# Raw-Bass two-layer LoRA residual kernel: prologue reordered, first-batch x loads split per chunk, and the A0·A1 Gram product moved to float32r hi/lo stacks

A Trainium2 kernel in raw Bass, reviewed for correctness before it was run.

## The reference

~~~python
import numpy as np
import jax
import jax.numpy as jnp
def _softmax(x, axis=-1):
    return jax.nn.softmax(x, axis=axis)
def _gelu(x):
    return jax.nn.gelu(x, approximate=True)
def _silu(x):
    return jax.nn.silu(x)
def _sigmoid(x):
    return jax.nn.sigmoid(x)
def _layernorm(x, axis=-1, eps=1e-05):
    m = jnp.mean(x, axis=axis, keepdims=True)
    v = jnp.var(x, axis=axis, keepdims=True)
    return (x - m) / jnp.sqrt(v + eps)
def _scatter_add(tgt, idx, src, axis=0):
    return tgt.at[idx].add(src)
def _segment_sum(src, seg, n):
    return jax.ops.segment_sum(src, seg, n)
kernel_name = 'mk_cond_resid_d2_seqx_r2_b44e0b'
def setup_inputs(seed: int=0):
    np.random.seed(seed)
    _w = jnp.asarray
    def _rec_inputs():
        import jax
        import jax.numpy as jnp
        _rk = jax.random.key(seed)
        x = -0.000125 + 0.9999 * jax.random.normal(jax.random.fold_in(_rk, 1), (8, 512, 2048), jnp.float32)
        _lenS = 512 - jax.random.randint(jax.random.fold_in(_rk, 7), (8,), 0, max(1, 512 // 4) + 1, jnp.int32)
        _lenS2 = 512 - jax.random.randint(jax.random.fold_in(_rk, 8), (8,), 0, max(1, 512 // 4) + 1, jnp.int32)
        itok_B_3_7 = jax.random.randint(jax.random.fold_in(_rk, 11), (8,), 3, 8, jnp.int32)
        itok_B_0_15 = jax.random.randint(jax.random.fold_in(_rk, 12), (8,), 0, 16, jnp.int32)
        return (x, itok_B_3_7, itok_B_0_15)
    x, itok_B_3_7, itok_B_0_15 = _rec_inputs()
    def _L0_cond_setup():
        import jax, jax.numpy as jnp
        import numpy as np
        RANK = 16
        ALPHA = 16.0
        SCALING = ALPHA / RANK
        N_ADAPTERS = 8
        IN_F = 2048
        OUT_F = 2048
        BATCH = 4
        SEQ = 1024
        key = jax.random.key(seed)
        kx, ka, kb, ki = jax.random.split(key, 4)
        x = jax.random.normal(kx, (BATCH, SEQ, IN_F), dtype=jnp.float32)
        A = jax.random.normal(ka, (N_ADAPTERS, OUT_F, RANK), dtype=jnp.float32) * 0.02
        B = jax.random.normal(kb, (N_ADAPTERS, RANK, IN_F), dtype=jnp.float32) * 0.02
        adapter_ids = jax.random.randint(ki, (BATCH,), 0, N_ADAPTERS, dtype=jnp.int32)
        return {'x': x, 'A': A, 'B': B, 'adapter_ids': adapter_ids}
    _L0_cond_all = _L0_cond_setup()
    _L0_cond_in = {k: v for k, v in _L0_cond_all.items() if k in ('A', 'B')}
    del _L0_cond_all
    def _L1_cond_setup():
        import jax, jax.numpy as jnp
        import numpy as np
        SCALING = 16.0 / 16
        key = jax.random.key(seed)
        k1, k2, k3, k4, k5 = jax.random.split(key, 5)
        B, S, D_IN, D_OUT, R, N_ADPT = (8, 1024, 2048, 2048, 16, 16)
        x = jax.random.normal(k1, (B, S, D_IN), dtype=jnp.float32)
        adapter_indices = jax.random.randint(k2, (B,), 0, N_ADPT, dtype=jnp.int32)
        W = jax.random.normal(k3, (D_IN, D_OUT), dtype=jnp.float32) * 0.02
        lora_A = jax.random.normal(k4, (N_ADPT, D_IN, R), dtype=jnp.float32) * 0.02
        lora_B = jax.random.normal(k5, (N_ADPT, R, D_OUT), dtype=jnp.float32) * 0.02
        return {'x': x, 'adapter_indices': adapter_indices, 'W': W, 'lora_A': lora_A, 'lora_B': lora_B}
    _L1_cond_all = _L1_cond_setup()
    _L1_cond_in = {k: v for k, v in _L1_cond_all.items() if k in ('W', 'lora_A', 'lora_B')}
    del _L1_cond_all
    return {'x': x, 'itok_B_3_7': itok_B_3_7, 'itok_B_0_15': itok_B_0_15, 'L0_cond_A': _L0_cond_in['A'], 'L0_cond_B': _L0_cond_in['B'], 'L1_cond_W': _L1_cond_in['W'], 'L1_cond_lora_A': _L1_cond_in['lora_A'], 'L1_cond_lora_B': _L1_cond_in['lora_B']}
def reference(x, itok_B_3_7, itok_B_0_15, L0_cond_A, L0_cond_B, L1_cond_W, L1_cond_lora_A, L1_cond_lora_B):
    import jax
    import jax.numpy as jnp
    def _L0_cond_ref(x, A, B, adapter_ids):
        import jax, jax.numpy as jnp
        import numpy as np
        RANK = 16
        ALPHA = 16.0
        SCALING = ALPHA / RANK
        N_ADAPTERS = 8
        IN_F = 2048
        OUT_F = 2048
        BATCH = 4
        SEQ = 1024
        B_sel = B[adapter_ids]
        A_sel = A[adapter_ids]
        Bx = jnp.einsum('bni,bri->bnr', x, B_sel)
        out = jnp.einsum('bnr,bor->bno', Bx, A_sel)
        return out * SCALING
    def _L1_cond_ref(x, adapter_indices, W, lora_A, lora_B):
        import jax, jax.numpy as jnp
        import numpy as np
        SCALING = 16.0 / 16
        base_out = jnp.einsum('bsi,io->bso', x, W)
        A = lora_A[adapter_indices]
        Bm = lora_B[adapter_indices]
        xr = jnp.einsum('bsi,bir->bsr', x, A)
        lora_out = jnp.einsum('bsr,bro->bso', xr, Bm)
        return base_out + lora_out * SCALING
    x = x + _L0_cond_ref(x, L0_cond_A, L0_cond_B, itok_B_3_7)
    x = x + _L1_cond_ref(x, itok_B_0_15, L1_cond_W, L1_cond_lora_A, L1_cond_lora_B)
    return x
_drawn_inputs = setup_inputs
def setup_inputs(seed=0):
    import zlib
    import numpy as np
    out = dict(_drawn_inputs(seed))
    spreads = {}
    factors = {}
    for name, (base, spread) in spreads.items():
        noise = np.random.default_rng([zlib.crc32(name.encode()), seed]).standard_normal(out[name].shape)
        drawn = base * np.exp(spread * noise) if base else spread * noise
        out[name] = jnp.asarray(drawn.astype(out[name].dtype))
    for name, factor in factors.items():
        out[name] = (out[name] * factor).astype(out[name].dtype)
    return out
~~~

## The kernel before

This version passed the check below.

~~~python
from contextlib import ExitStack
import concourse.bass as bass
from concourse import mybir
F32 = mybir.dt.float32
F32R = mybir.dt.float32r
I32 = mybir.dt.int32
ALU = mybir.AluOpType
P = 128
def lora_residual_program(nc, xT, ids0, ids1, A0, A0n, B0, W, A1, B1, yT):
    NB = ids0.shape[1]
    NA0, R, D = A0.shape
    NA1 = B1.shape[0]
    C = D // P
    N = xT.shape[3]
    HALF = C // 2
    REP = P // R
    BANDS = 4
    BAND = P // BANDS
    LEAD = 9
    with ExitStack() as ctx:
        def sb(name, shape, dt=F32):
            return ctx.enter_context(nc.sbuf_tensor(name, shape, dt))
        def pb(name, shape):
            return ctx.enter_context(nc.psum_tensor(name, shape, F32))
        def sem(name):
            return ctx.enter_context(nc.semaphore(name))
        h_hi = [sb(f"h_hi{i}", [P, C, N], F32R) for i in range(2)]
        h_lo = [sb(f"h_lo{i}", [P, C, N], F32R) for i in range(2)]
        w_raw = [sb(f"w_raw{i}", [P, C + 1, P]) for i in range(2)]
        w_hi = [sb(f"w_hi{i}", [P, C + 1, P], F32R) for i in range(2)]
        w_lo = [sb(f"w_lo{i}", [P, C, P], F32R) for i in range(2)]
        xh = [sb(f"xh{i}", [P, 2, N]) for i in range(2)]
        b_raw = sb("b_raw", [P, C, R])
        a1_raw = sb("a1_raw", [P, C, R])
        a0_raw = sb("a0_raw", [P, C, R])
        lr_stk = [sb(f"lr_stk{i}", [P, 2, 2, 2, 2, R], F32R) for i in range(2)]
        a0_rep = [sb(f"a0_rep{i}", [P, 2, REP, R]) for i in range(2)]
        g_stk = sb("g_stk", [P, 2, 2, 2, R], F32R)
        a_raw = [sb(f"a_raw{i}", [P, 2 * P]) for i in range(2)]
        a_stk = [sb(f"a_stk{i}", [P, 2 * P], F32R) for i in range(2)]
        bx_stk = sb("bx_stk", [P, N], F32R)
        xr_stk = sb("xr_stk", [P, N], F32R)
        y_out = [sb(f"y_out{i}", [P, N]) for i in range(2)]
        ids = sb("ids", [1, 2, NB], I32)
        y_ps = [pb(f"y_ps{i}", [P, N]) for i in range(2)]
        hd_ps = pb("hd_ps", [P, 2, N])
        lr_ps = pb("lr_ps", [P, N])
        g_ps = pb("g_ps", [P, R])
        ids_loaded = sem("ids_loaded")
        w_loaded = [sem(f"w_loaded{i}") for i in range(2)]
        x_loaded = [sem(f"x_loaded{i}") for i in range(2)]
        a_loaded = [sem(f"a_loaded{i}") for i in range(2)]
        b_loaded = sem("b_loaded")
        a1_loaded = sem("a1_loaded")
        a0_loaded = sem("a0_loaded")
        y_stored = [sem(f"y_stored{i}") for i in range(2)]
        w_hi_done = sem("w_hi_done")
        w_lo_done = sem("w_lo_done")
        main_done = sem("main_done")
        y_hi_added = sem("y_hi_added")
        y_done = sem("y_done")
        a0_rep_done = sem("a0_rep_done")
        lr_hi_done = sem("lr_hi_done")
        x_hi_done = sem("x_hi_done")
        prep_mm_done = sem("prep_mm_done")
        a_hi_done = sem("a_hi_done")
        a_lo_done = sem("a_lo_done")
        x_joined = sem("x_joined")
        hd_done = sem("hd_done")
        h_added = sem("h_added")
        h_hi_done = sem("h_hi_done")
        lo_done = sem("lo_done")
        g_hi_done = sem("g_hi_done")
        g_lo_done = sem("g_lo_done")
        bx_hi_done = sem("bx_hi_done")
        bx_lo_done = sem("bx_lo_done")
        bx_done = sem("bx_done")
        xr_done = sem("xr_done")
        xr_hi_done = sem("xr_hi_done")
        xr_lo_done = sem("xr_lo_done")
        xr_stacked = sem("xr_stacked")
        lr_zeroed = sem("lr_zeroed")
        g_zeroed = sem("g_zeroed")
        block = ctx.enter_context(nc.Block())
        def two(chunk):
            return bass.ds(chunk, 2)
        @block.sync
        def _(sp):
            sp.dma_start(ids[:, 0, :], ids0).then_inc(ids_loaded, 16)
            sp.dma_start(ids[:, 1, :], ids1).then_inc(ids_loaded, 16)
            sp.wait_ge(ids_loaded, 32)
            def id0(b):
                return sp.value_load(ids[0:1, 0, bass.ds(b, 1)], min_val=0, max_val=NA0 - 1)
            def id1(b):
                return sp.value_load(ids[0:1, 1, bass.ds(b, 1)], min_val=0, max_val=NA1 - 1)
            def rows_rep(dst, src):
                return dst, src.unsqueeze(0).broadcast_to([REP, R, src.shape[-1]])
            def load_w(b, j, u, a1, first=False):
                if not first:
                    sp.wait_ge(w_lo_done, b * C + j - 1)
                sp.dma_start(w_raw[u][:, 0:C, :], W[bass.ds(j, 1), :, :, :].rearrange("a p c n -> (a p) c n")
                             ).then_inc(w_loaded[u], 16)
                dst, src = rows_rep(w_raw[u][:, C, :], B1[bass.ds(a1, 1), :, bass.ds(j * P, P)]
                                    .rearrange("a r n -> (a r) n"))
                sp.dma_start(dst, src).then_inc(w_loaded[u], 16)
            def load_x(bp, j, u, first=False):
                if not first:
                    sp.wait_ge(lo_done, bp * C + j - 1)
                sp.dma_start(xh[u][:, :, :], xT[bass.ds(bp * HALF + j, 1), :, :, :]
                             .rearrange("a p c n -> (a p) c n")).then_inc(x_loaded[u], 16)
            def load_a(bp, k, u, a0, first=False):
                if not first:
                    sp.wait_ge(a_lo_done, bp * HALF + k - 1)
                dst, src = rows_rep(a_raw[u][:, :], A0[bass.ds(a0, 1), :, bass.ds(k * 2 * P, 2 * P)]
                                    .rearrange("a r n -> (a r) n"))
                sp.dma_start(dst, src).then_inc(a_loaded[u], 16)
            def load_low_rank(bp, a0, a1, first=False):
                if not first:
                    sp.wait_ge(prep_mm_done, bp * HALF)
                for dst, src, a, loaded in ((b_raw, B0, a0, b_loaded), (a1_raw, A1, a1, a1_loaded),
                                            (a0_raw, A0n, a0, a0_loaded)):
                    sp.dma_start(dst[:, :, :], src[bass.ds(a, 1), :, :, :].rearrange("a p c r -> (a p) c r")
                                 ).then_inc(loaded, 16)
            def store_y(s, u):
                sp.wait_ge(y_done, s + 1)
                sp.dma_start(yT[bass.ds(s, 1), :, :].rearrange("a p n -> (a p) n"), y_out[u][:, :]
                             ).then_inc(y_stored[u], 16)
            for u in range(2):
                sp.sem_inc(y_stored[u], 1)
            a0, a1 = id0(0), id1(0)
            load_low_rank(0, a0, a1, first=True)
            for u in range(2):
                load_x(0, u, u, first=True)
            with sp.Fori(1, HALF // 2) as jj:
                for u in range(2):
                    load_x(0, 2 * jj + u, u)
            for u in range(2):
                load_w(0, u, u, a1, first=True)
            for u in range(2):
                load_a(0, u, u, a0, first=True)
            with sp.Fori(1, HALF // 2) as kk:
                for u in range(2):
                    load_a(0, 2 * kk + u, u, a0)
            def batch(b, prep=True, first=False):
                a1_now = id1(b)
                if prep:
                    a0, a1 = id0(b + 1), id1(b + 1)
                    load_low_rank(b + 1, a0, a1)
                def slot(jj, u, kind):
                    j = 2 * jj + u
                    if not (first and isinstance(j, int) and j < 2):
                        load_w(b, j, u, a1_now)
                    if kind == "x":
                        load_x(b + 1, j, u)
                    elif kind == "h":
                        load_a(b + 1, j - HALF, u, a0)
                    if not (first and isinstance(j, int) and j < 3):
                        store_y(b * C + j - 3, 1 - u)
                ahead = 2 if first else 0
                for jj in range(ahead):
                    for u in range(2):
                        slot(jj, u, "x")
                if prep:
                    with sp.Fori(ahead, HALF // 2) as jj:
                        for u in range(2):
                            slot(jj, u, "x")
                    with sp.Fori(HALF // 2, HALF) as jj:
                        for u in range(2):
                            slot(jj, u, "h")
                else:
                    with sp.Fori(0, HALF) as jj:
                        for u in range(2):
                            slot(jj, u, None)
            batch(0, first=True)
            with sp.Fori(1, NB - 1) as b:
                batch(b)
            batch(NB - 1, prep=False)
            for s in range(NB * C - 3, NB * C):
                store_y(s, s % 2)
            for u in range(2):
                sp.wait_ge(y_stored[u], 16 * (NB * C // 2) + 1)
        @block.scalar
        def _(act):
            def split_w(s, u, first=False):
                act.wait_ge(w_loaded[u], (s - u) * 16 + 32)
                if not first:
                    act.wait_ge(main_done, s)
                act.copy(w_hi[u][:, :, :], w_raw[u][:, :, :]).then_inc(w_hi_done, 1)
            def x_step(bp, par, j, u, first=False):
                if not first:
                    act.wait_ge(prep_mm_done, bp * HALF + j - 1)
                for which, (raw, loaded) in enumerate(((b_raw, b_loaded), (a1_raw, a1_loaded))):
                    act.wait_ge(loaded, bp * 16 + 16)
                    last = act.copy(lr_stk[u][:, :, which, :, 0, :],
                                    raw[:, two(2 * j), :].unsqueeze(2).broadcast_to([P, 2, 2, R]))
                last.then_inc(lr_hi_done, 1)
                act.wait_ge(a0_loaded, bp * 16 + 16)
                act.copy(a0_rep[u][:, :, :, :],
                         a0_raw[:, two(2 * j), :].unsqueeze(2).broadcast_to([P, 2, REP, R])
                         ).then_inc(a0_rep_done, 1)
                act.wait_ge(x_loaded[u], (bp * HALF + j - u) * 8 + 16)
                act.copy(h_hi[par][:, two(2 * j), :], xh[u][:, :, :]).then_inc(x_hi_done, 1)
            def bx_split(bp):
                act.wait_ge(prep_mm_done, (bp + 1) * HALF)
                act.copy(bx_stk[0:P // 2, :], lr_ps[0:P // 2, :]).then_inc(bx_hi_done, 1)
                act.copy(g_stk[:, 1, :, 0, :], g_ps[:, :].unsqueeze(1).broadcast_to([P, 2, R])
                         ).then_inc(g_hi_done, 1)
                act.wait_ge(bx_lo_done, bp + 1)
                act.copy(bx_stk[P // 2:P, :], bx_stk[0:P // 2, :].bitcast(F32)).then_inc(bx_done, 1)
            def a_split(bp, j, u, first=False):
                n = bp * HALF + j - HALF
                act.wait_ge(a_loaded[u], (n - u) * 8 + 16)
                if not first:
                    act.wait_ge(hd_done, n - 1)
                act.copy(a_stk[u][:, :], a_raw[u][:, :]).then_inc(a_hi_done, 1)
            def h_split(bp, par, j, u):
                k = j - HALF
                act.wait_ge(h_added, bp * HALF + k + 1)
                act.copy(h_hi[par][:, two(2 * k), :], xh[u][:, :, :]).then_inc(h_hi_done, 1)
            def xr_split(b):
                act.wait_ge(xr_done, b + 1)
                act.copy(xr_stk[P // 2:P, :], lr_ps[P // 2:P, :]).then_inc(xr_hi_done, 1)
                act.wait_ge(xr_lo_done, b + 1)
                act.copy(xr_stk[0:P // 2, :], xr_stk[P // 2:P, :].bitcast(F32)).then_inc(xr_stacked, 1)
            for u in range(2):
                x_step(0, 0, u, u, first=True)
            with act.Fori(1, HALF // 2) as jj:
                for u in range(2):
                    x_step(0, 0, 2 * jj + u, u)
            for u in range(2):
                split_w(u, u, first=True)
            bx_split(0)
            for u in range(2):
                a_split(0, HALF + u, u, first=True)
                h_split(0, 0, HALF + u, u)
            xr_split(0)
            with act.Fori(HALF // 2 + 1, HALF) as jj:
                for u in range(2):
                    a_split(0, 2 * jj + u, u)
                    h_split(0, 0, 2 * jj + u, u)
            def batch(b, par, prep=True, first=False):
                def x_slot(j, u, w_split=True):
                    if w_split:
                        split_w(b * C + j + 1, 1 - u)
                    x_step(b + 1, 1 - par, j, u)
                if not first:
                    xr_split(b)
                    if prep:
                        act.wait_ge(xr_lo_done, b + 1)
                if not prep:
                    split_w(b * C + 1, 1)
                    with act.Fori(1, HALF) as jj:
                        for u in range(2):
                            split_w(b * C + 2 * jj + u, u)
                    return
                if first:
                    x_slot(0, 0, w_split=False)
                    x_slot(1, 1)
                with act.Fori(1 if first else 0, HALF // 2) as jj:
                    for u in range(2):
                        x_slot(2 * jj + u, u)
                bx_split(b + 1)
                with act.Fori(HALF // 2, HALF) as jj:
                    for u in range(2):
                        j = 2 * jj + u
                        a_split(b + 1, j, u)
                        split_w(b * C + j + 1, 1 - u)
                        h_split(b + 1, 1 - par, j, u)
            batch(0, 0, first=True)
            batch(1, 1)
            with act.Fori(1, NB // 2 - 1) as pair:
                for par in range(2):
                    batch(2 * pair + par, par)
            batch(NB - 2, 0)
            batch(NB - 1, 1, prep=False)
        @block.vector
        def _(dve):
            def split_w(s, u):
                dve.wait_ge(w_hi_done, s + 1)
                dve.tensor_tensor(w_hi[u][P // 2:P, C, :], w_raw[u][P // 2:P, C, :],
                                  w_hi[u][P // 2:P, C, :].bitcast(F32), ALU.subtract)
                dve.tensor_tensor(w_lo[u][:, :, :], w_raw[u][:, 0:C, :],
                                  w_hi[u][:, 0:C, :].bitcast(F32), ALU.subtract).then_inc(w_lo_done, 1)
            def x_step(bp, par, j, u):
                dve.wait_ge(lr_hi_done, bp * HALF + j + 1)
                for which, raw in enumerate((b_raw, a1_raw)):
                    dve.tensor_tensor(lr_stk[u][:, :, which, :, 1, :],
                                      raw[:, two(2 * j), :].unsqueeze(2).broadcast_to([P, 2, 2, R]),
                                      lr_stk[u][:, :, which, :, 0, :].bitcast(F32), ALU.subtract)
                dve.wait_ge(x_hi_done, bp * HALF + j + 1)
                dve.tensor_tensor(h_lo[par][:, two(2 * j), :], xh[u][:, :, :],
                                  h_hi[par][:, two(2 * j), :].bitcast(F32), ALU.subtract).then_inc(lo_done, 1)
            def bx_split(bp):
                dve.wait_ge(bx_hi_done, bp + 1)
                dve.tensor_tensor(bx_stk[BAND:2 * BAND, :], lr_ps[BAND:2 * BAND, :],
                                  bx_stk[BAND:2 * BAND, :].bitcast(F32), ALU.subtract).then_inc(bx_lo_done, 1)
                dve.wait_ge(g_hi_done, bp + 1)
                dve.tensor_tensor(g_stk[P // 2:P, 1, :, 0, :],
                                  g_ps[P // 2:P, :].unsqueeze(1).broadcast_to([P // 2, 2, R]),
                                  g_stk[P // 2:P, 1, :, 0, :].bitcast(F32), ALU.subtract).then_inc(g_lo_done, 1)
                dve.wait_ge(g_lo_done, bp + 1)
                dve.memset(g_ps[:, :], 0.0)
            def join_x(bp, par, j, u):
                k = j - HALF
                dve.wait_ge(lo_done, bp * C + HALF)
                dve.tensor_tensor(xh[u][:, :, :], h_hi[par][:, two(2 * k), :].bitcast(F32),
                                  h_lo[par][:, two(2 * k), :].bitcast(F32), ALU.add).then_inc(x_joined, 1)
            def a_split(bp, j, u):
                dve.wait_ge(a_hi_done, bp * HALF + j - HALF + 1)
                dve.tensor_tensor(a_stk[u][P // 2:P, :], a_raw[u][P // 2:P, :],
                                  a_stk[u][P // 2:P, :].bitcast(F32), ALU.subtract).then_inc(a_lo_done, 1)
            def h_split(bp, par, j, u):
                k = j - HALF
                n = bp * HALF + k
                dve.wait_ge(x_joined, n + 1)
                dve.wait_ge(hd_done, n + 1)
                dve.tensor_tensor(xh[u][:, :, :], hd_ps[:, :, :], xh[u][:, :, :], ALU.add).then_inc(h_added, 1)
                dve.wait_ge(h_hi_done, n + 1)
                dve.tensor_tensor(h_lo[par][:, two(2 * k), :], xh[u][:, :, :],
                                  h_hi[par][:, two(2 * k), :].bitcast(F32), ALU.subtract).then_inc(lo_done, 1)
            def xr_split(b):
                dve.wait_ge(xr_hi_done, b + 1)
                dve.tensor_tensor(xr_stk[3 * BAND:P, :], lr_ps[3 * BAND:P, :],
                                  xr_stk[3 * BAND:P, :].bitcast(F32), ALU.subtract).then_inc(xr_lo_done, 1)
                dve.wait_ge(xr_lo_done, b + 1)
                dve.memset(lr_ps[:, :], 0.0).then_inc(lr_zeroed, 1)
            def finish_y(b, par, j, u):
                s = b * C + j
                dve.wait_ge(main_done, s + 2)
                dve.wait_ge(y_stored[u], (s - u) * 8 + 1)
                one = bass.ds(j, 1)
                dve.tensor_tensor(y_out[u][:, :], y_ps[u][:, :],
                                  h_hi[par][:, one, :].rearrange("p a n -> p (a n)").bitcast(F32),
                                  ALU.add).then_inc(y_hi_added, 1)
                dve.wait_ge(y_hi_added, s + 1)
                dve.tensor_tensor(y_out[u][:, :], y_out[u][:, :],
                                  h_lo[par][:, one, :].rearrange("p a n -> p (a n)").bitcast(F32),
                                  ALU.add).then_inc(y_done, 1)
            dve.memset(g_ps[:, :], 0.0)
            dve.memset(lr_ps[:, :], 0.0).then_inc(lr_zeroed, 1)
            dve.memset(g_stk[:, :, :, :, :].bitcast(F32), 0.0).then_inc(g_zeroed, 1)
            for u in range(2):
                x_step(0, 0, u, u)
            with dve.Fori(1, HALF // 2) as jj:
                for u in range(2):
                    x_step(0, 0, 2 * jj + u, u)
            for u in range(2):
                split_w(u, u)
            bx_split(0)
            for u in range(2):
                a_split(0, HALF + u, u)
                join_x(0, 0, HALF + u, u)
                h_split(0, 0, HALF + u, u)
            xr_split(0)
            with dve.Fori(HALF // 2 + 1, HALF) as jj:
                for u in range(2):
                    j = 2 * jj + u
                    a_split(0, j, u)
                    join_x(0, 0, j, u)
                    h_split(0, 0, j, u)
            def batch(b, par, prep=True, first=False):
                def x_slot(j, u, w_split=True):
                    if w_split:
                        split_w(b * C + j + 1, 1 - u)
                    x_step(b + 1, 1 - par, j, u)
                    finish_y(b, par, j, u)
                if not first:
                    xr_split(b)
                if not prep:
                    with dve.Fori(0, HALF - 1) as jj:
                        for u in range(2):
                            j = 2 * jj + u
                            split_w(b * C + j + 1, 1 - u)
                            finish_y(b, par, j, u)
                    split_w(b * C + C - 1, 1)
                    for j in range(C - 2, C):
                        finish_y(b, par, j, j % 2)
                    return
                if first:
                    x_slot(0, 0, w_split=False)
                    x_slot(1, 1)
                with dve.Fori(1 if first else 0, HALF // 2) as jj:
                    for u in range(2):
                        x_slot(2 * jj + u, u)
                bx_split(b + 1)
                with dve.Fori(HALF // 2, HALF) as jj:
                    for u in range(2):
                        j = 2 * jj + u
                        a_split(b + 1, j, u)
                        join_x(b + 1, 1 - par, j, u)
                        split_w(b * C + j + 1, 1 - u)
                        h_split(b + 1, 1 - par, j, u)
                        finish_y(b, par, j, u)
            batch(0, 0, first=True)
            batch(1, 1)
            with dve.Fori(1, NB // 2 - 1) as pair:
                for par in range(2):
                    batch(2 * pair + par, par)
            batch(NB - 2, 0)
            batch(NB - 1, 1, prep=False)
        @block.tensor
        def _(pe):
            def low_rank_in(bp, par, j, u):
                pe.wait_ge(lr_zeroed, bp + 1)
                pe.wait_ge(lo_done, bp * C + j + 1)
                for c in range(2):
                    cols = lr_stk[u][:, c, :, :, :, :].rearrange("p w d s r -> p (w d s r)")
                    for x in (h_hi[par], h_lo[par]):
                        pe.matmul(lr_ps[:, :], cols,
                                  x[:, bass.ds(2 * j + c, 1), :].rearrange("p a n -> p (a n)"),
                                  start=False, stop=False, skip_group_check=True)
                pe.wait_ge(a0_rep_done, bp * HALF + j + 1)
                for c in range(2):
                    last = pe.matmul(g_ps[:, :], a0_rep[u][:, c, :, :].rearrange("p a r -> p (a r)"),
                                     a1_raw[:, bass.ds(2 * j + c, 1), :].rearrange("p a r -> p (a r)"),
                                     start=False, stop=False, skip_group_check=True)
                last.then_inc(prep_mm_done, 1)
            def low_rank_join(bp):
                pe.wait_ge(bx_done, bp + 1)
                pe.wait_ge(g_lo_done, bp + 1)
                pe.matmul(lr_ps[:, :], g_stk[:, :, :, :, :].rearrange("p w d s r -> p (w d s r)"), bx_stk[:, :],
                          start=False, stop=True, skip_group_check=True).then_inc(xr_done, 1)
            def h_delta(bp, j, u, first=False):
                n = bp * HALF + j - HALF
                pe.wait_ge(bx_done, bp + 1)
                pe.wait_ge(a_lo_done, n + 1)
                if not first:
                    pe.wait_ge(h_added, n)
                for c in range(2):
                    last = pe.matmul(hd_ps[:, c, :], a_stk[u][:, c * P:(c + 1) * P], bx_stk[:, :],
                                     start=True, stop=True)
                last.then_inc(hd_done, 1)
            def main(b, par, j, u, chunks):
                for c in chunks:
                    if c == 0:
                        pe.wait_ge(w_lo_done, b * C + j + 1)
                    for w, h in ((w_hi, h_hi), (w_hi, h_lo), (w_lo, h_hi)):
                        pe.matmul(y_ps[u][:, :], w[u][:, c, :], h[par][:, c, :],
                                  start=(c == 0 and w is w_hi and h is h_hi), stop=False)
            def low_rank_out(b, u):
                pe.wait_ge(xr_stacked, b + 1)
                pe.matmul(y_ps[u][:, :], w_hi[u][:, C, :], xr_stk[:, :], start=False, stop=True
                          ).then_inc(main_done, 1)
            def slot(b, par, j, u):
                pe.wait_ge(lo_done, (b + 1) * C - 1)
                main(b, par, j, u, range(C - 2))
                pe.wait_ge(lo_done, (b + 1) * C)
                main(b, par, j, u, range(C - 2, C))
                low_rank_out(b, u)
            def batch(b, par, prep=True, first=False):
                if not prep:
                    with pe.Fori(0, HALF) as jj:
                        for u in range(2):
                            slot(b, par, 2 * jj + u, u)
                    return
                if first:
                    for done, steps in ((2, (0, 1)), (3, (2, 3))):
                        slot(b, par, done, done % 2)
                        for j in steps:
                            low_rank_in(b + 1, 1 - par, j, j % 2)
                with pe.Fori(2 if first else 0, HALF // 2) as jj:
                    for u in range(2):
                        slot(b, par, 2 * jj + u, u)
                        low_rank_in(b + 1, 1 - par, 2 * jj + u, u)
                with pe.Fori(HALF // 2, HALF) as jj:
                    for u in range(2):
                        j = 2 * jj + u
                        main(b, par, j, u, range(LEAD))
                        h_delta(b + 1, j, u)
                        main(b, par, j, u, range(LEAD, C))
                        low_rank_out(b, u)
                low_rank_join(b + 1)
            pe.sem_inc(main_done, 1)
            with pe.Fori(0, HALF // 2) as jj:
                for u in range(2):
                    low_rank_in(0, 0, 2 * jj + u, u)
            low_rank_join(0)
            h_delta(0, HALF, 0, first=True)
            for k in range(HALF):
                if k + 1 < HALF:
                    h_delta(0, HALF + k + 1, (k + 1) % 2)
                pe.wait_ge(lo_done, HALF + k + 1)
                for u in range(2):
                    main(0, 0, u, u, (2 * k, 2 * k + 1))
            for u in range(2):
                low_rank_out(0, u)
            batch(0, 0, first=True)
            batch(1, 1)
            with pe.Fori(1, NB // 2 - 1) as pair:
                for par in range(2):
                    batch(2 * pair + par, par)
            batch(NB - 2, 0)
            batch(NB - 1, 1, prep=False)
_INS = ["xT", "ids0", "ids1", "A0", "A0n", "B0", "W", "A1", "B1"]
def kernel(x, itok_B_3_7, itok_B_0_15, L0_cond_A, L0_cond_B, L1_cond_W, L1_cond_lora_A, L1_cond_lora_B):
    import numpy as np
    import concourse.bacc as bacc
    from concourse.bass_utils import run_bass_kernel_spmd
    nb, n, d = x.shape
    c = d // P
    a0, b0, w, a1, b1 = (np.asarray(v) for v in (L0_cond_A, L0_cond_B, L1_cond_W, L1_cond_lora_A,
                                                 L1_cond_lora_B))
    r = a0.shape[2]
    laid = {
        "xT": np.asarray(x).transpose(0, 2, 1).reshape(nb, c // 2, 2, P, n).transpose(0, 1, 3, 2, 4)
                           .reshape(nb * c // 2, P, 2, n),
        "ids0": np.asarray(itok_B_3_7).reshape(1, nb),
        "ids1": np.asarray(itok_B_0_15).reshape(1, nb),
        "A0": a0.transpose(0, 2, 1),
        "A0n": a0.reshape(-1, c, P, r).transpose(0, 2, 1, 3),
        "B0": b0.reshape(-1, r, c, P).transpose(0, 3, 2, 1),
        "W": w.reshape(c, P, c, P).transpose(2, 1, 0, 3),
        "A1": a1.reshape(-1, c, P, r).transpose(0, 2, 1, 3),
        "B1": b1,
    }
    nc = bacc.Bacc("TRN2", target_bir_lowering=False, num_devices=1)
    arrays, args = {}, []
    for name in _INS:
        a = np.ascontiguousarray(laid[name])
        arrays[f"in_{name}"] = a
        args.append(nc.dram_tensor(f"in_{name}", a.shape, mybir.dt.from_np(a.dtype), kind="ExternalInput").ap())
    out = nc.dram_tensor("out_y", (nb * c, P, n), F32, kind="ExternalOutput").ap()
    lora_residual_program(nc, *args, out)
    got = run_bass_kernel_spmd(nc, [arrays], core_ids=[0]).results[0]["out_y"]
    return np.ascontiguousarray(got.reshape(nb, d, n).transpose(0, 2, 1))
~~~

## The change

The change shortens the start of the kernel. First-batch x is loaded and split one 128-row chunk at a time, weights 0, 2 and 3 are fetched earlier, and the prologue's `a_split` and `join_x` run one step ahead of the delta that needs them. The small product g = A0ᵀA1 stops using an fp32 matmul. A0 is stacked as float32r hi and lo halves, multiplied with the hi/lo A1 columns already in `lr_stk`, and the result is split into `g_hi` and `g_lo` for two joining matmuls.

~~~diff
--- before.py
+++ after.py
@@ -33,10 +33,11 @@
         b_raw = sb("b_raw", [P, C, R])
         a1_raw = sb("a1_raw", [P, C, R])
         a0_raw = sb("a0_raw", [P, C, R])
         lr_stk = [sb(f"lr_stk{i}", [P, 2, 2, 2, 2, R], F32R) for i in range(2)]
-        a0_rep = [sb(f"a0_rep{i}", [P, 2, REP, R]) for i in range(2)]
-        g_stk = sb("g_stk", [P, 2, 2, 2, R], F32R)
+        a0_stk = [sb(f"a0_stk{i}", [P, 2, REP, R], F32R) for i in range(2)]
+        g_hi = sb("g_hi", [P, 2, 2, 2, R], F32R)
+        g_lo = sb("g_lo", [P, 2, 2, 2, R], F32R)
         a_raw = [sb(f"a_raw{i}", [P, 2 * P]) for i in range(2)]
         a_stk = [sb(f"a_stk{i}", [P, 2 * P], F32R) for i in range(2)]
         bx_stk = sb("bx_stk", [P, N], F32R)
         xr_stk = sb("xr_stk", [P, N], F32R)
@@ -44,11 +45,12 @@
         ids = sb("ids", [1, 2, NB], I32)
         y_ps = [pb(f"y_ps{i}", [P, N]) for i in range(2)]
         hd_ps = pb("hd_ps", [P, 2, N])
         lr_ps = pb("lr_ps", [P, N])
-        g_ps = pb("g_ps", [P, R])
+        g_ps = pb("g_ps", [P, 2 * R])
         ids_loaded = sem("ids_loaded")
         w_loaded = [sem(f"w_loaded{i}") for i in range(2)]
+        x0_loaded = [sem(f"x0_loaded{i}") for i in range(4)]
         x_loaded = [sem(f"x_loaded{i}") for i in range(2)]
         a_loaded = [sem(f"a_loaded{i}") for i in range(2)]
         b_loaded = sem("b_loaded")
         a1_loaded = sem("a1_loaded")
@@ -58,10 +60,11 @@
         w_lo_done = sem("w_lo_done")
         main_done = sem("main_done")
         y_hi_added = sem("y_hi_added")
         y_done = sem("y_done")
-        a0_rep_done = sem("a0_rep_done")
         lr_hi_done = sem("lr_hi_done")
+        x0_hi_done = sem("x0_hi_done")
+        x0_lo_done = sem("x0_lo_done")
         x_hi_done = sem("x_hi_done")
         prep_mm_done = sem("prep_mm_done")
         a_hi_done = sem("a_hi_done")
         a_lo_done = sem("a_lo_done")
@@ -79,9 +82,8 @@
         xr_hi_done = sem("xr_hi_done")
         xr_lo_done = sem("xr_lo_done")
         xr_stacked = sem("xr_stacked")
         lr_zeroed = sem("lr_zeroed")
-        g_zeroed = sem("g_zeroed")
         block = ctx.enter_context(nc.Block())
         def two(chunk):
             return bass.ds(chunk, 2)
         @block.sync
@@ -102,11 +104,17 @@
                              ).then_inc(w_loaded[u], 16)
                 dst, src = rows_rep(w_raw[u][:, C, :], B1[bass.ds(a1, 1), :, bass.ds(j * P, P)]
                                     .rearrange("a r n -> (a r) n"))
                 sp.dma_start(dst, src).then_inc(w_loaded[u], 16)
-            def load_x(bp, j, u, first=False):
-                if not first:
-                    sp.wait_ge(lo_done, bp * C + j - 1)
+            def load_x0(jj, first=False):
+                for u in range(2):
+                    for c in range(2):
+                        if not first:
+                            sp.wait_ge((x0_lo_done, lo_done)[c], 2 * jj + u - 1)
+                        sp.dma_start(xh[u][:, c, :], xT[bass.ds(2 * jj + u, 1), :, c, :]
+                                     .rearrange("a p n -> (a p) n")).then_inc(x0_loaded[2 * u + c], 16)
+            def load_x(bp, j, u):
+                sp.wait_ge(lo_done, bp * C + j - 1)
                 sp.dma_start(xh[u][:, :, :], xT[bass.ds(bp * HALF + j, 1), :, :, :]
                              .rearrange("a p c n -> (a p) c n")).then_inc(x_loaded[u], 16)
             def load_a(bp, k, u, a0, first=False):
                 if not first:
@@ -128,18 +136,21 @@
             for u in range(2):
                 sp.sem_inc(y_stored[u], 1)
             a0, a1 = id0(0), id1(0)
             load_low_rank(0, a0, a1, first=True)
-            for u in range(2):
-                load_x(0, u, u, first=True)
-            with sp.Fori(1, HALF // 2) as jj:
-                for u in range(2):
-                    load_x(0, 2 * jj + u, u)
-            for u in range(2):
-                load_w(0, u, u, a1, first=True)
+            load_x0(0, first=True)
+            load_x0(1)
+            load_w(0, 0, 0, a1, first=True)
+            with sp.Fori(2, HALF // 2) as jj:
+                load_x0(jj)
             for u in range(2):
                 load_a(0, u, u, a0, first=True)
-            with sp.Fori(1, HALF // 2) as kk:
+            load_w(0, 1, 1, a1, first=True)
+            load_w(0, 2, 0, a1)
+            for u in range(2):
+                load_a(0, 2 + u, u, a0)
+            load_w(0, 3, 1, a1)
+            with sp.Fori(2, HALF // 2) as kk:
                 for u in range(2):
                     load_a(0, 2 * kk + u, u, a0)
             def batch(b, prep=True, first=False):
                 a1_now = id1(b)
@@ -147,9 +158,9 @@
                     a0, a1 = id0(b + 1), id1(b + 1)
                     load_low_rank(b + 1, a0, a1)
                 def slot(jj, u, kind):
                     j = 2 * jj + u
-                    if not (first and isinstance(j, int) and j < 2):
+                    if not (first and isinstance(j, int) and j < 4):
                         load_w(b, j, u, a1_now)
                     if kind == "x":
                         load_x(b + 1, j, u)
                     elif kind == "h":
@@ -185,27 +196,36 @@
                 act.wait_ge(w_loaded[u], (s - u) * 16 + 32)
                 if not first:
                     act.wait_ge(main_done, s)
                 act.copy(w_hi[u][:, :, :], w_raw[u][:, :, :]).then_inc(w_hi_done, 1)
-            def x_step(bp, par, j, u, first=False):
+            def low_rank_split(bp, j, u, first=False):
                 if not first:
                     act.wait_ge(prep_mm_done, bp * HALF + j - 1)
                 for which, (raw, loaded) in enumerate(((b_raw, b_loaded), (a1_raw, a1_loaded))):
                     act.wait_ge(loaded, bp * 16 + 16)
-                    last = act.copy(lr_stk[u][:, :, which, :, 0, :],
-                                    raw[:, two(2 * j), :].unsqueeze(2).broadcast_to([P, 2, 2, R]))
-                last.then_inc(lr_hi_done, 1)
+                    act.copy(lr_stk[u][:, :, which, :, 0, :],
+                             raw[:, two(2 * j), :].unsqueeze(2).broadcast_to([P, 2, 2, R]))
                 act.wait_ge(a0_loaded, bp * 16 + 16)
-                act.copy(a0_rep[u][:, :, :, :],
+                act.copy(a0_stk[u][:, :, :, :],
                          a0_raw[:, two(2 * j), :].unsqueeze(2).broadcast_to([P, 2, REP, R])
-                         ).then_inc(a0_rep_done, 1)
-                act.wait_ge(x_loaded[u], (bp * HALF + j - u) * 8 + 16)
+                         ).then_inc(lr_hi_done, 1)
+            def x0_steps(jj, first=False):
+                for u in range(2):
+                    j = 2 * jj + u
+                    low_rank_split(0, j, u, first=first)
+                    for c in range(2):
+                        act.wait_ge(x0_loaded[2 * u + c], jj * 16 + 16)
+                        act.copy(h_hi[0][:, bass.ds(2 * j + c, 1), :].rearrange("p a n -> p (a n)"),
+                                 xh[u][:, c, :]).then_inc(x0_hi_done, 1)
+            def x_step(bp, par, j, u):
+                low_rank_split(bp, j, u)
+                act.wait_ge(x_loaded[u], ((bp - 1) * HALF + j - u) * 8 + 16)
                 act.copy(h_hi[par][:, two(2 * j), :], xh[u][:, :, :]).then_inc(x_hi_done, 1)
             def bx_split(bp):
                 act.wait_ge(prep_mm_done, (bp + 1) * HALF)
                 act.copy(bx_stk[0:P // 2, :], lr_ps[0:P // 2, :]).then_inc(bx_hi_done, 1)
-                act.copy(g_stk[:, 1, :, 0, :], g_ps[:, :].unsqueeze(1).broadcast_to([P, 2, R])
-                         ).then_inc(g_hi_done, 1)
+                act.copy(g_hi[:, 1, :, :, :].rearrange("p d s r -> p d (s r)"),
+                         g_ps[:, :].unsqueeze(1).broadcast_to([P, 2, 2 * R])).then_inc(g_hi_done, 1)
                 act.wait_ge(bx_lo_done, bp + 1)
                 act.copy(bx_stk[P // 2:P, :], bx_stk[0:P // 2, :].bitcast(F32)).then_inc(bx_done, 1)
             def a_split(bp, j, u, first=False):
                 n = bp * HALF + j - HALF
@@ -221,24 +241,28 @@
                 act.wait_ge(xr_done, b + 1)
                 act.copy(xr_stk[P // 2:P, :], lr_ps[P // 2:P, :]).then_inc(xr_hi_done, 1)
                 act.wait_ge(xr_lo_done, b + 1)
                 act.copy(xr_stk[0:P // 2, :], xr_stk[P // 2:P, :].bitcast(F32)).then_inc(xr_stacked, 1)
+            x0_steps(0, first=True)
+            with act.Fori(1, HALF // 2 - 1) as jj:
+                x0_steps(jj)
+            split_w(0, 0, first=True)
+            x0_steps(HALF // 2 - 1)
+            a_split(0, HALF, 0, first=True)
+            a_split(0, HALF + 1, 1, first=True)
+            bx_split(0)
+            h_split(0, 0, HALF, 0)
+            split_w(1, 1, first=True)
+            a_split(0, HALF + 2, 0)
+            h_split(0, 0, HALF + 1, 1)
+            xr_split(0)
+            with act.Fori(HALF // 2 + 1, HALF - 1) as jj:
+                for u in range(2):
+                    a_split(0, 2 * jj + u + 1, 1 - u)
+                    h_split(0, 0, 2 * jj + u, u)
+            a_split(0, C - 1, 1)
             for u in range(2):
-                x_step(0, 0, u, u, first=True)
-            with act.Fori(1, HALF // 2) as jj:
-                for u in range(2):
-                    x_step(0, 0, 2 * jj + u, u)
-            for u in range(2):
-                split_w(u, u, first=True)
-            bx_split(0)
-            for u in range(2):
-                a_split(0, HALF + u, u, first=True)
-                h_split(0, 0, HALF + u, u)
-            xr_split(0)
-            with act.Fori(HALF // 2 + 1, HALF) as jj:
-                for u in range(2):
-                    a_split(0, 2 * jj + u, u)
-                    h_split(0, 0, 2 * jj + u, u)
+                h_split(0, 0, C - 2 + u, u)
             def batch(b, par, prep=True, first=False):
                 def x_slot(j, u, w_split=True):
                     if w_split:
                         split_w(b * C + j + 1, 1 - u)
@@ -280,25 +304,41 @@
                 dve.tensor_tensor(w_hi[u][P // 2:P, C, :], w_raw[u][P // 2:P, C, :],
                                   w_hi[u][P // 2:P, C, :].bitcast(F32), ALU.subtract)
                 dve.tensor_tensor(w_lo[u][:, :, :], w_raw[u][:, 0:C, :],
                                   w_hi[u][:, 0:C, :].bitcast(F32), ALU.subtract).then_inc(w_lo_done, 1)
-            def x_step(bp, par, j, u):
+            def low_rank_split(bp, j, u):
                 dve.wait_ge(lr_hi_done, bp * HALF + j + 1)
                 for which, raw in enumerate((b_raw, a1_raw)):
                     dve.tensor_tensor(lr_stk[u][:, :, which, :, 1, :],
                                       raw[:, two(2 * j), :].unsqueeze(2).broadcast_to([P, 2, 2, R]),
                                       lr_stk[u][:, :, which, :, 0, :].bitcast(F32), ALU.subtract)
-                dve.wait_ge(x_hi_done, bp * HALF + j + 1)
+                dve.tensor_tensor(a0_stk[u][:, :, REP // 2:REP, :],
+                                  a0_raw[:, two(2 * j), :].unsqueeze(2).broadcast_to([P, 2, REP // 2, R]),
+                                  a0_stk[u][:, :, REP // 2:REP, :].bitcast(F32), ALU.subtract)
+            def x0_steps(jj):
+                for u in range(2):
+                    j = 2 * jj + u
+                    low_rank_split(0, j, u)
+                    for c in range(2):
+                        one = bass.ds(2 * j + c, 1)
+                        dve.wait_ge(x0_hi_done, 2 * j + c + 1)
+                        dve.tensor_tensor(h_lo[0][:, one, :].rearrange("p a n -> p (a n)"), xh[u][:, c, :],
+                                          h_hi[0][:, one, :].rearrange("p a n -> p (a n)").bitcast(F32),
+                                          ALU.subtract).then_inc((x0_lo_done, lo_done)[c], 1)
+            def x_step(bp, par, j, u):
+                low_rank_split(bp, j, u)
+                dve.wait_ge(x_hi_done, (bp - 1) * HALF + j + 1)
                 dve.tensor_tensor(h_lo[par][:, two(2 * j), :], xh[u][:, :, :],
                                   h_hi[par][:, two(2 * j), :].bitcast(F32), ALU.subtract).then_inc(lo_done, 1)
             def bx_split(bp):
                 dve.wait_ge(bx_hi_done, bp + 1)
                 dve.tensor_tensor(bx_stk[BAND:2 * BAND, :], lr_ps[BAND:2 * BAND, :],
                                   bx_stk[BAND:2 * BAND, :].bitcast(F32), ALU.subtract).then_inc(bx_lo_done, 1)
                 dve.wait_ge(g_hi_done, bp + 1)
-                dve.tensor_tensor(g_stk[P // 2:P, 1, :, 0, :],
-                                  g_ps[P // 2:P, :].unsqueeze(1).broadcast_to([P // 2, 2, R]),
-                                  g_stk[P // 2:P, 1, :, 0, :].bitcast(F32), ALU.subtract).then_inc(g_lo_done, 1)
+                dve.tensor_tensor(g_lo[:, 1, :, :, :].rearrange("p d s r -> p d (s r)"),
+                                  g_ps[:, :].unsqueeze(1).broadcast_to([P, 2, 2 * R]),
+                                  g_hi[:, 1, :, :, :].rearrange("p d s r -> p d (s r)").bitcast(F32),
+                                  ALU.subtract).then_inc(g_lo_done, 1)
                 dve.wait_ge(g_lo_done, bp + 1)
                 dve.memset(g_ps[:, :], 0.0)
             def join_x(bp, par, j, u):
                 k = j - HALF
@@ -308,14 +348,16 @@
             def a_split(bp, j, u):
                 dve.wait_ge(a_hi_done, bp * HALF + j - HALF + 1)
                 dve.tensor_tensor(a_stk[u][P // 2:P, :], a_raw[u][P // 2:P, :],
                                   a_stk[u][P // 2:P, :].bitcast(F32), ALU.subtract).then_inc(a_lo_done, 1)
+            def add_delta(bp, j, u):
+                n = bp * HALF + j - HALF
+                dve.wait_ge(x_joined, n + 1)
+                dve.wait_ge(hd_done, n + 1)
+                dve.tensor_tensor(xh[u][:, :, :], hd_ps[:, :, :], xh[u][:, :, :], ALU.add).then_inc(h_added, 1)
             def h_split(bp, par, j, u):
                 k = j - HALF
                 n = bp * HALF + k
-                dve.wait_ge(x_joined, n + 1)
-                dve.wait_ge(hd_done, n + 1)
-                dve.tensor_tensor(xh[u][:, :, :], hd_ps[:, :, :], xh[u][:, :, :], ALU.add).then_inc(h_added, 1)
                 dve.wait_ge(h_hi_done, n + 1)
                 dve.tensor_tensor(h_lo[par][:, two(2 * k), :], xh[u][:, :, :],
                                   h_hi[par][:, two(2 * k), :].bitcast(F32), ALU.subtract).then_inc(lo_done, 1)
             def xr_split(b):
@@ -337,28 +379,33 @@
                                   h_lo[par][:, one, :].rearrange("p a n -> p (a n)").bitcast(F32),
                                   ALU.add).then_inc(y_done, 1)
             dve.memset(g_ps[:, :], 0.0)
             dve.memset(lr_ps[:, :], 0.0).then_inc(lr_zeroed, 1)
-            dve.memset(g_stk[:, :, :, :, :].bitcast(F32), 0.0).then_inc(g_zeroed, 1)
-            for u in range(2):
-                x_step(0, 0, u, u)
-            with dve.Fori(1, HALF // 2) as jj:
-                for u in range(2):
-                    x_step(0, 0, 2 * jj + u, u)
-            for u in range(2):
-                split_w(u, u)
+            dve.memset(g_hi[:, 0, :, :, :].bitcast(F32), 0.0)
+            dve.memset(g_lo[:, 0, :, :, :].bitcast(F32), 0.0)
+            def h0_step(j, u, ahead=True):
+                add_delta(0, j, u)
+                if ahead:
+                    a_split(0, j + 1, 1 - u)
+                    join_x(0, 0, j + 1, 1 - u)
+                h_split(0, 0, j, u)
+            x0_steps(0)
+            with dve.Fori(1, HALF // 2 - 1) as jj:
+                x0_steps(jj)
+            split_w(0, 0)
+            x0_steps(HALF // 2 - 1)
+            a_split(0, HALF, 0)
+            join_x(0, 0, HALF, 0)
             bx_split(0)
-            for u in range(2):
-                a_split(0, HALF + u, u)
-                join_x(0, 0, HALF + u, u)
-                h_split(0, 0, HALF + u, u)
+            h0_step(HALF, 0)
+            split_w(1, 1)
+            h0_step(HALF + 1, 1)
             xr_split(0)
-            with dve.Fori(HALF // 2 + 1, HALF) as jj:
-                for u in range(2):
-                    j = 2 * jj + u
-                    a_split(0, j, u)
-                    join_x(0, 0, j, u)
-                    h_split(0, 0, j, u)
+            with dve.Fori(HALF // 2 + 1, HALF - 1) as jj:
+                for u in range(2):
+                    h0_step(2 * jj + u, u)
+            h0_step(C - 2, 0)
+            h0_step(C - 1, 1, ahead=False)
             def batch(b, par, prep=True, first=False):
                 def x_slot(j, u, w_split=True):
                     if w_split:
                         split_w(b * C + j + 1, 1 - u)
@@ -388,8 +435,9 @@
                         j = 2 * jj + u
                         a_split(b + 1, j, u)
                         join_x(b + 1, 1 - par, j, u)
                         split_w(b * C + j + 1, 1 - u)
+                        add_delta(b + 1, j, u)
                         h_split(b + 1, 1 - par, j, u)
                         finish_y(b, par, j, u)
             batch(0, 0, first=True)
             batch(1, 1)
@@ -408,19 +456,20 @@
                     for x in (h_hi[par], h_lo[par]):
                         pe.matmul(lr_ps[:, :], cols,
                                   x[:, bass.ds(2 * j + c, 1), :].rearrange("p a n -> p (a n)"),
                                   start=False, stop=False, skip_group_check=True)
-                pe.wait_ge(a0_rep_done, bp * HALF + j + 1)
                 for c in range(2):
-                    last = pe.matmul(g_ps[:, :], a0_rep[u][:, c, :, :].rearrange("p a r -> p (a r)"),
-                                     a1_raw[:, bass.ds(2 * j + c, 1), :].rearrange("p a r -> p (a r)"),
+                    last = pe.matmul(g_ps[:, :], a0_stk[u][:, c, :, :].rearrange("p a r -> p (a r)"),
+                                     lr_stk[u][:, c, 1, 0, :, :].rearrange("p s r -> p (s r)"),
                                      start=False, stop=False, skip_group_check=True)
                 last.then_inc(prep_mm_done, 1)
             def low_rank_join(bp):
                 pe.wait_ge(bx_done, bp + 1)
                 pe.wait_ge(g_lo_done, bp + 1)
-                pe.matmul(lr_ps[:, :], g_stk[:, :, :, :, :].rearrange("p w d s r -> p (w d s r)"), bx_stk[:, :],
-                          start=False, stop=True, skip_group_check=True).then_inc(xr_done, 1)
+                for g in (g_hi, g_lo):
+                    last = pe.matmul(lr_ps[:, :], g[:, :, :, :, :].rearrange("p w d s r -> p (w d s r)"),
+                                     bx_stk[:, :], start=False, stop=True, skip_group_check=True)
+                last.then_inc(xr_done, 1)
             def h_delta(bp, j, u, first=False):
                 n = bp * HALF + j - HALF
                 pe.wait_ge(bx_done, bp + 1)
                 pe.wait_ge(a_lo_done, n + 1)
@@ -453,10 +502,11 @@
                         for u in range(2):
                             slot(b, par, 2 * jj + u, u)
                     return
                 if first:
-                    for done, steps in ((2, (0, 1)), (3, (2, 3))):
-                        slot(b, par, done, done % 2)
+                    low_rank_in(b + 1, 1 - par, 0, 0)
+                    for j, steps in ((2, (1, 2)), (3, (3,))):
+                        slot(b, par, j, j % 2)
                         for j in steps:
                             low_rank_in(b + 1, 1 - par, j, j % 2)
                 with pe.Fori(2 if first else 0, HALF // 2) as jj:
                     for u in range(2):
@@ -473,18 +523,18 @@
             pe.sem_inc(main_done, 1)
             with pe.Fori(0, HALF // 2) as jj:
                 for u in range(2):
                     low_rank_in(0, 0, 2 * jj + u, u)
+            h_delta(0, HALF, 0, first=True)
             low_rank_join(0)
-            h_delta(0, HALF, 0, first=True)
             for k in range(HALF):
                 if k + 1 < HALF:
                     h_delta(0, HALF + k + 1, (k + 1) % 2)
                 pe.wait_ge(lo_done, HALF + k + 1)
                 for u in range(2):
                     main(0, 0, u, u, (2 * k, 2 * k + 1))
-            for u in range(2):
-                low_rank_out(0, u)
+                    if k + 1 == HALF:
+                        low_rank_out(0, u)
             batch(0, 0, first=True)
             batch(1, 1)
             with pe.Fori(1, NB // 2 - 1) as pair:
                 for par in range(2):
~~~

## The check

The check is the build for the chip, then a run in the instruction-level simulator with its race detector on. The run must end, and the outputs must be finite and agree with the reference within bounds. The ways it can end:

A. it passes
B. a data race: two accesses to the same memory (SBUF, PSUM or DRAM) that nothing orders, a PSUM bank conflict among them
C. a semaphore race: a wait that different increments can meet, or an increment or clear that is not ordered with a wait and can change what the wait sees
D. deadlock or hang: instructions wait on each other for ever, whether the build finds the cycle, the simulator stops, or the run times out
E. NaN or inf turns up in an output or on the way
F. wrong values: finite, but they differ from the reference by more than the check allows
G. a read of memory that was never written or still holds another tile's data, or an access out of bounds
H. the build refuses the kernel: no space, an operand or instruction that the hardware rules do not allow, or a check of the builder such as low-precision accumulation
I. the chip stops the program with an error

## The review, before the run

Sizes used: C=16, HALF=8, R=16, REP=8, NB=8, N=512.

**Space.** SBUF comes to about 211,008 bytes per partition, 512 more than before. The Trainium skill's SBUF page gives about 208 KiB (212,992) usable, so it fits. PSUM stays at six banks: `g_ps` grows to 128 bytes and every other tensor fills whole banks.

**Algebra of g.** Row p = rep·16+r0 of `g_ps` holds A0hi for p<64 and A0lo above. Columns are (s r), with A1hi then A1lo. `bx_stk` repeats with p%16 = r0, so summing over p gives (A0hi+A0lo)·A1s·bx. It lands on `lr_ps` rows 64+32d+16s+r, the layout `lr_stk` already uses. `xr_split` and `low_rank_out` sum over s, so the result is right. The `w=0` halves of `g_hi` and `g_lo` are zeroed at the start, and the `w=1` halves are fully written by ACT and DVE.

**Two joining matmuls.** Both use `start=False, stop=True`, so the second must add after a stop. The old code never depended on that. The skill's PSUM page says the last-matmul flag leaves the written bits alone, so the second accumulates. `skip_group_check=True` covers the group check. This place deserves the least trust.

**g_ps.** The memset covers all 32 columns. Later matmuls wait on `lr_zeroed`, which DVE increments after that memset. DVE reads `g_ps` only after `g_hi_done`, so the ACT and DVE reads do not collide.

**a0_stk and lr_stk.** `lr_hi_done` moved to the a0 copy, the last ACT write of the step. DVE then writes the lo halves, and PE waits `lo_done`. Reuse waits `prep_mm_done >= bp*8+j-1`, the count after step j-2. `a0_raw` is now read by DVE, and its reload waits `prep_mm_done`, which follows `lo_done`.

**x0 path.**
- There are four semaphores, each with one 16-count load per jj, and the wait is `jj*16+16`.
- Refilling `xh[u][:, c]` waits for 2jj+u-1 on `x0_lo_done` or `lo_done`, exactly step j-2.
- `x0_hi_done` rises twice per step, matching the wait `2*j+c+1`.
- `lo_done` still rises once per step, so 8+8 = C holds.
- For bp≥1, `x_loaded` and `x_hi_done` count from `bp-1`, in agreement with their increments.

**Prologue order.**
- ACT splits A steps 8 and 9 before `bx_split(0)`, and SP's first two `load_a` calls do not wait.
- PE `h_delta(8)` needs `bx_done` 1 and `a_lo_done` 1. DVE adds it, splits step 9, joins step 9, then waits for ACT's `h_hi`.
- PE `h_delta(9)` needs `h_added` 1 and `a_lo_done` 2, both reached.
- `load_w(0, 2, 0)` needs `w_lo_done` 1, which comes before `x0_steps(3)` on DVE.
- `load_w(0, 3, 1)` needs 2, from `split_w(1, 1)`, whose load was already issued.
- `load_a(4)` needs `a_lo_done` 3, from `h0_step(9)`. ACT `a_split(10)` needs `hd_done` 1.
- DVE `xr_split(0)` follows `h0_step(9)`, which needs ACT `h_split(9)`; ACT runs that before `xr_split`. No cycle appears.

**Reuse in the prologue.** `join_x(j+1)` writes `xh[1-u]` after DVE finished `h_split(j-1)`, which had waited for ACT's read. `load_x(1,0)` waits `lo_done >= 15`, after step 14.

**First batch.**
- `low_rank_in(1,0)` precedes slot 2 and needs `lo_done` 17 and `lr_zeroed` 2. DVE gives 17 before any `finish_y`.
- ACT `x_step(1, j=2)` needs `prep_mm_done` 9, given by that call. Step 3 needs 10, given after slot 2.
- Slot 2 overwrites `y_ps[0]` after `w_lo_done` 3, which DVE raises after `finish_y(0)`.
- SP skips `load_w` for j<4, matching the four loads already made.
- The inner `for j in steps` shadows `j` only after `slot` has used it.

**Earlier main_done.** `low_rank_out(0, 0)` now comes before the last matmuls of u=1. Those use `w_hi[1]` and `y_ps[1]`, so splitting weight 2 and reading `y_ps[0]` touch nothing live.

**Same-engine writes without their own increment** rely on a later increment of the same engine, as the passing version did.

**Numerics.** All four hi/lo products of g are kept. g contributes about 0.07 to xr against about 0.9, so float32r rounding residue is negligible.

**Operands.** Both g operands are float32r, contiguous, with 32 moving columns. The new DVE patterns have no higher rank than the old `lr_stk` ones.

Chances: A 86%, B 4%, C 1%, D 2%, E 1%, F 3%, G 1%, H 2%, I 0%.

Forecast: A

## The result

The version failed with a data race.

~~~text
RaceCondition: Single-core race (core 0)
WRITE(xh0) without proper synchronization with prior op READ(xh0) which is DVE instruction #55, but this WRITE is only synchronized with DVE instructions through #54.
Prior Instruction I-2137 : DVE TensorTensor wait:S[h_hi_done]>=1 out=[dt.float32r@h_lo0_set:[[8192, 128], [1, 1024]]] in=[dt.float32@xh0_set:[[1024, 128], [1, 1024]], dt.float32@h_hi0_set:[[8192, 128], [1, 1024]]] op=AluOpType.subtract  update:S[lo_done]++1
Current Instruction I-2147 : DVE TensorTensor wait:S[lo_done]>=8 out=[dt.float32@xh0_set:[[1024, 128], [1, 1024]]] in=[dt.float32@h_hi0_set+2048:[[8192, 128], [1, 1024]], dt.float32@h_lo0_set+2048:[[8192, 128], [1, 1024]]] op=AluOpType.add  update:S[x_joined]++1
~~~

## The repair

A later version passed the same check. Against the failing version:

~~~diff
--- before.py
+++ after.py
@@ -343,6 +343,7 @@
             def join_x(bp, par, j, u):
                 k = j - HALF
                 dve.wait_ge(lo_done, bp * C + HALF)
+                dve.wait_ge(lo_done, bp * C + j - 1)
                 dve.tensor_tensor(xh[u][:, :, :], h_hi[par][:, two(2 * k), :].bitcast(F32),
                                   h_lo[par][:, two(2 * k), :].bitcast(F32), ALU.add).then_inc(x_joined, 1)
             def a_split(bp, j, u):
~~~

## Why

The race is on `xh0` in the first-batch prologue, between two DVE instructions: the read in `h_split(0, 0, HALF, 0)` and the later write in `join_x` for j=10.

**Identifying the pair.** The prior instruction waits `h_hi_done>=1` and writes `h_lo0` from offset 0, so it is `h_split` with j=8. The current one reads `h_hi0_set+2048`. A chunk is 512 elements, so that is chunk 4, k=2, j=10, u=0. It is called from `h0_step(HALF + 1, 1)`, through `join_x(0, 0, j + 1, 1 - u)`.

**Counting DVE data instructions**, executed trips included:
- 4 memsets and 40 in the four `x0_steps` trips (5 per step, 8 steps).
- 2 in `split_w(0, 0)`, 1 each in `a_split` and `join_x` for j=8, and 3 in `bx_split(0)`. The total is 51.
- `add_delta(8)` is 52, `a_split(9)` is 53, `join_x(9)` is 54 and `h_split(8)` is 55.
- `split_w(1, 1)` is 56 and 57, `add_delta(9)` is 58, `a_split(10)` is 59 and `join_x(10)` is 60.

This agrees with the message: the read is #55, and the write is synchronized only through #54.

**Why only through #54.** `join_x` waits `lo_done, bp * C + HALF`, which is 8 and was reached by the eight x steps. `h_split(8)` raises `lo_done` to 9, and `join_x(10)` does not ask for that. The furthest completion DVE has waited for by then is `x_joined` 2, in `add_delta(9)`, which is the increment of `join_x(9)`, #54. Other routes reach no further:
- `hd_done` 2 comes from a PE matmul that had waited for `h_added` 1 and `a_lo_done` 2. PE's wait for `lo_done` 9 comes after it.
- `w_hi_done` 2 and `a_hi_done` 3 come from ACT copies behind `h_added` 1 and `hd_done` 1.

**What the change did.** In the old prologue the order was `join_x(8)`, `h_split(8)`, `a_split(9)`, `join_x(9)`, then `h_split(9)`, which waited for `x_joined` 2. Because `join_x(9)` stood behind `h_split(8)`, that wait covered the read as well. `h0_step` moves `join_x(j+1)` ahead of `h_split(j)`, so the same wait now ends one instruction short.

By the code, `join_x(12)` to `join_x(15)` have the same gap. `join_x(11)` is covered, because `xr_split(0)` waits for `xr_lo_done`, whose instruction follows `h_split(9)`. The message names one pair, so for these later trips the gap rests on the code alone.

**The repair.** `dve.wait_ge(lo_done, bp * C + j - 1)` asks for exactly the increment of `h_split(j-2)`, the last reader of the same `xh[u]`. That is 9 for j=10 and 14 for j=15. For j=8 and j=9 it asks 7 and 8, which the existing wait already gives. From j=10 on, `h_split(j-2)` precedes `join_x(j)` in DVE order, so the wait adds no cycle.

It supplies the missing order rather than hiding the pair from the checker. It is the whole repair, so the rest of the change has no part in the fault, including the float32r g stacks, the two joining matmuls, the split x0 loads and the earlier `low_rank_out`. The later batches were already covered: `finish_y` waits for `y_hi_added`, whose instruction follows `h_split`, before the next `join_x`.

## On a chip

Harm on a chip is not shown and looks unlikely: VectorE's queue is strict FIFO, and by the count four DVE instructions lie between the reported read and its overwrite, and two in the later trips. The Trainium skill's VectorE page does measure stale same-engine read-after-write results without a semaphore, but says one intervening DVE op removed them. It measures no write-after-read case, so this rests on the documentation and the code, not on a run.

## The review in hindsight

The review looked at the right pair and closed it wrongly: "`join_x(j+1)` writes `xh[1-u]` after DVE finished `h_split(j-1)`, which had waited for ACT's read." With j=9 that is exactly `join_x(10)` against `h_split(8)`. "Finished" was taken from program order on DVE, and no wait was quoted for it.

The wait actually in `join_x` is `lo_done, bp * C + HALF`, that is 8, while `h_split(8)` makes the count 9. Setting these two numbers side by side would have shown the gap.

The line "rely on a later increment of the same engine, as the passing version did" speaks of writes without an increment, and `h_split(8)` has one; but the same mechanism had covered its read, and the reordering moved the increment that did so. In the old order `join_x(9)`, whose `x_joined` is waited for, stood behind `h_split(8)`; in `h0_step` it stands before it. The code also waits explicitly on DVE's own counts elsewhere, as in `dve.wait_ge(y_hi_added, s + 1)`, a sign that program order alone was not being relied on.

The checks for deadlock, semaphore counts, the g algebra and the second matmul after a stop agree with the later pass, since the repair touches none of them.

## What to carry to other kernels

When instructions of one engine are reordered to run a step ahead, list for each reused buffer the last reader on that same engine, and find the wait that reaches its completion increment. In this run, program order on DVE did not count as synchronization for the race detector. A wait on an engine's own later increment does not cover what stands behind that increment in its stream, so moving the incrementing instruction forward can uncover a read without any wait being edited. Compare the awaited number with the value the last reader produces, trip by trip.
